# A change to a kernel

A Trainium2 kernel in raw Bass. Each change is traced through the code before it is run; then its result is given, and at the end why.

## The inputs

From the reference program:

~~~python
kernel_name = 'mk_prb_d2_jaxref_r8_f5b2c4'
~~~

The reference program's inputs, by name, type and shape:

~~~text
L0_attn_x: float32 [16, 256, 128]
L0_attn_Wq: float32 [128, 128]
L0_attn_Wk: float32 [128, 128]
L0_attn_Wv: float32 [128, 128]
L0_attn_Wo: float32 [128, 128]
L0_ffn_Wg: float32 [128, 8]
L0_ffn_bg: float32 [8]
L0_ffn_W1: float32 [8, 128, 512]
L0_ffn_b1: float32 [8, 512]
L0_ffn_W2: float32 [8, 512, 128]
L0_ffn_b2: float32 [8, 128]
L1_attn_w_qkv: float32 [128, 384]
L1_attn_w_proj: float32 [128, 128]
L1_attn_b_proj: float32 [128]
L1_ffn_W_r: float32 [128, 128]
L1_ffn_W_k: float32 [128, 128]
L1_ffn_W_v: float32 [128, 128]
L1_ffn_mu_r: float32 [128]
L1_ffn_mu_k: float32 [128]
~~~

## The kernel

This version passes the check below. Parts that the changes do not touch are left out, as marked.

~~~python
from contextlib import ExitStack
import numpy as np
import concourse.bass as bass
from concourse import mybir
P = 128
D = 128
H, DH = 16, 8
B, T = 16, 256
TOK = B * T
NT = TOK // P
GT = 4
NG = NT // GT
NE, HID, TOPK = 8, 512, 2
NC = HID // P
NS = TOK * TOPK // P + NE - 1
EPS_LN, EPS_DEN, EPS_GATE = 1e-5, 1e-6, 1e-8
BIG = 3.0e38
# ... lines 18 to 24 stand in the diff
    _at += _n
NCONST = _at
def constant_table():
    c = np.zeros((P, NCONST), np.float32)
    row, col = np.arange(P)[:, None], np.arange(P)[None, :]
    def put(name, a):
        lo, hi = CONSTS[name]
        c[:, lo:hi] = a
    put("ident", row == col)
# ... lines 34 to 40 stand in the diff
    ang = (np.arange(T, dtype=np.float32)[:, None] * inv[None, :].astype(np.float32)).astype(np.float32)
    cos, sin = np.cos(ang), np.sin(ang)
    cos = np.tile(np.concatenate([cos, cos], 1), (1, 2 * H))
    sin = np.tile(np.concatenate([sin, -sin], 1), (1, 2 * H))
    put("cos", cos.reshape(2, P, 2 * D).transpose(1, 0, 2).reshape(P, -1))
    put("sin", sin.reshape(2, P, 2 * D).transpose(1, 0, 2).reshape(P, -1))
    put("first", NE - np.arange(NE))
    put("tile_no", 1 + np.arange(NT))
    put("pair_no", 2 * row + np.arange(TOPK))
    put("slot_row", TOK * TOPK + 256 + row + P * np.arange(NS))
    return c
def build(nc, x_in, Wq, Wk, Wv, Wo, Wg, bg, W1, b1, W2, b2, w_qkv, w_proj, b_proj, W_r, W_k, W_v,
# ... lines 53 to 55 left out
    ds = bass.ds
    st = ExitStack()
    def sbuf(name, shape, dt=f32):
        return st.enter_context(nc.sbuf_tensor(name, shape, dt))
    def sem(name):
        return st.enter_context(nc.semaphore(name))
# ... lines 62 to 64 left out
    def const(name):
        lo, hi = CONSTS[name]
        return cst[:, lo:hi]
    ident = const("ident")
    x_sb = sbuf("x_sb", [P, NT, D])
    xn = [sbuf(f"xn{p}", [P, GT, D]) for p in range(2)]
# ... lines 71 to 76 left out
    wT = sbuf("wT", [P, 7, P])
    wg_sb = sbuf("wg_sb", [P, NE])
    wqkv2 = sbuf("wqkv2", [P, 3 * D])
    wproj = sbuf("wproj", [P, D])
    mu = sbuf("mu", [P, 2])
# ... lines 82 to 86 left out
    bias3 = sbuf("bias3", [3, NBIAS], bf16)
    ones_bf = sbuf("ones_bf", [P, P], bf16)
# ... lines 89 to 91 left out
    mv = [sbuf(f"mv{p}", [P, GT, 2]) for p in range(2)]
    ve = [sbuf(f"ve{p}", [P, GT]) for p in range(2)]
    rstd = [sbuf(f"rstd{p}", [P, GT]) for p in range(2)]
    mhalf = sbuf("mhalf", [P, GT])
    eps_ln = sbuf("eps_ln", [P, GT])
# ... lines 97 to 127 left out
    hid = [sbuf(f"hid{n}", [P, HID]) for n in range(2)]
    hidT = [sbuf(f"hidT{n}", [P, NC, P]) for n in range(2)]
    outer = [sbuf(f"outer{r}", [P, H * DH * DH])[:, :] for r in range(2)]
    cq = sbuf("cq", [P, H * DH * DH])[:, :]
    att = sbuf("att", [P, 5, D])
# ... lines 133 to 141 stand in the diff
    bias_in, bias_split, bias_rows = sem("bias_in"), sem("bias_split"), sem("bias_rows")
    small_ready, pool_const = sem("small_ready"), sem("pool_const")
    ln_stats, ln_mv, ve_ready, rstd_ready = sem("ln_stats"), sem("ln_mv"), sem("ve_ready"), sem("rstd_ready")
    xn_ready, xT_ps, xT_ready = sem("xn_ready"), sem("xT_ps"), sem("xT_ready")
    xn_saved = [sem("xn_saved0"), sem("xn_saved1")]
    lg_ps, lg_ready, qkv_ps, qkv_raw = sem("lg_ps"), sem("lg_ready"), sem("qkv_ps"), sem("qkv_raw")
    route, gate_in, gate_exp = sem("route"), sem("gate_in"), sem("gate_exp")
    rank_in, rank_ps = sem("rank_in"), sem("rank_ps")
    hot_half = sem("hot_half")
    hot_ready, tab_ps, exp_ready, idx_ready = sem("hot_ready"), sem("tab_ps"), sem("exp_ready"), sem("idx_ready")
    sine_ready, cosine_ready, rot_ready, phi_parts, phi_ready = (
        sem("sine_ready"), sem("cosine_ready"), sem("rot_ready"), sem("phi_parts"), sem("phi_ready"))
    xg_in = [sem(f"xg_in{n}") for n in range(NX)]
    xgT_ps, xgT_ready, up_ps, gelu_ready = sem("xgT_ps"), sem("xgT_ready"), sem("up_ps"), sem("gelu_ready")
    hT_ps, hT_ready, down_ps, ye_ready = sem("hT_ps"), sem("hT_ready"), sem("down_ps"), sem("ye_ready")
    ye_out = [sem(f"ye_out{n}") for n in range(NX)]
    outer_ready, cum_ps, cq_ready, num_ready, y_ready = (
        sem("outer_ready"), sem("cum_ps"), sem("cq_ready"), sem("num_ready"), sem("y_ready"))
    den_ready, rden_ready, yT_ps, yT_ready, o_ps, o_ready, x_attn = (
        sem("den_ready"), sem("rden_ready"), sem("yT_ps"), sem("yT_ready"), sem("o_ps"), sem("o_ready"), sem("x_attn"))
    ITS = NG // 2
    def after_first(it):
        return not (isinstance(it, int) and it == 0)
# ... lines 165 to 167 left out
    def stats1_vector(v, g, p):
        for k in range(GT):
            last = nc.vector.bn_stats(stats[p][:, k, :], x_sb[:, ds(g * GT + k, 1), :])
        last.then_inc(ln_stats, 1)
        wait_alone(v, ln_stats, g + 1)
        for k in range(GT):
            last = nc.vector.bn_aggr(mv[p][:, k, :], stats[p][:, k, :])
        last.then_inc(ln_mv, 1)
    def norm1_vector(v, g, p):
        v.wait_ge(rstd_ready, g + 1)
        if not (isinstance(g, int) and g < 2):
            v.wait_ge(xT_ps, g - 1)
            v.wait_ge(xn_saved[p], (g // 2) * 16)
        for k in range(GT):
            last = nc.vector.tensor_scalar(xn[p][:, k, :], x_sb[:, ds(g * GT + k, 1), :].rearrange("p a d -> p (a d)"),
                                           mv[p][:, k, 0:1], rstd[p][:, k:k + 1], ALU.subtract, ALU.mult)
        last.then_inc(xn_ready, 1)
    def rstd_pool(pool, g, p):
        pool.wait_ge(ln_mv, g + 1)
        nc.gpsimd.tensor_tensor(ve[p][:, :], mv[p][:, :, 1], eps_ln[:, :], ALU.add).then_inc(ve_ready, 1)
        pool.wait_ge(ve_ready, g + 1)
        nc.gpsimd.tensor_tensor(rstd[p][:, :], ve[p][:, :], mhalf[:, :], ALU.pow).then_inc(rstd_ready, 1)
    def xT_tensor(pe, g, p):
        pe.wait_ge(xn_ready, g + 1)
        if not (isinstance(g, int) and g < 2):
            pe.wait_ge(xT_ready, g - 1)
        for k in range(GT):
            last = nc.tensor.transpose(ps[p][:, k * P:(k + 1) * P], xn[p][:, k, :], ident)
        last.then_inc(xT_ps, 1)
    def project1_tensor(pe, g, p):
        pe.wait_ge(xT_ready, g + 1)
        if not (isinstance(g, int) and g < 2):
# ... lines 200 to 210 left out
    def xT_scalar(act, g, p):
# ... lines 212 to 214 left out
        nc.scalar.copy(xT[p][:, :, :].rearrange("p a b -> p (a b)"), ps[p]).then_inc(xT_ready, 1)
# ... lines 216 to 223 left out
    def ahead_by_one(eng, first, then, between=None):
# ... lines 225 to 248 left out
    def xg_transpose(pe, base, s, shared=None):
# ... lines 250 to 256 left out
        nc.tensor.transpose(ps[6][:, 0:P], xg[n][:, :], ident).then_inc(xgT_ps, 1)
# ... lines 258 to 286 left out
    def out_copy(act, base, s):
# ... lines 288 to 291 left out
        nc.scalar.copy(ye[n][:, :], ps[7][:, 0:D]).then_inc(ye_ready, 1)
    def xgT_copy(act, base, s):
# ... lines 294 to 297 left out
        nc.scalar.copy(xgT[p][:, :], ps[6][:, 0:P]).then_inc(xgT_ready, 1)
# ... lines 299 to 304 left out
    def hidT_copy(act, base, s):
# ... lines 306 to 309 left out
        nc.scalar.copy(hidT[p][:, :, :].rearrange("p a b -> p (a b)"), ps[5]).then_inc(hT_ready, 1)
    def expert_scalar(act, base, s, last=NS, between=None):
# ... lines 312 to 323 left out
    def sine(pool, b, p):
# ... lines 325 to 328 left out
        nc.gpsimd.tensor_tensor(rot_e[p][:, :].rearrange("p (t c) -> p t c", t=2), tiles_of(b),
                                const("sin").rearrange("p (t c) -> p t c", t=2), ALU.mult).then_inc(sine_ready, 1)
    def rotary(v, b, p):
        if not (isinstance(b, int) and b < 2):
            v.wait_ge(phi_ready, b - 1)
        nc.vector.tensor_tensor(rot[p][:, :].rearrange("p (t c) -> p t c", t=2), tiles_of(b),
                                const("cos").rearrange("p (t c) -> p t c", t=2), ALU.mult).then_inc(cosine_ready, 1)
# ... lines 336 to 342 left out
    def exp_relu(act, b, p):
        act.wait_ge(rot_ready, b + 1)
        nc.scalar.activation(rot_e[p][:, :], rot[p][:, :], ACT.Exp)
        nc.scalar.activation(rot[p][:, :], rot[p][:, :], ACT.Relu).then_inc(phi_parts, 1)
    def phi(v, b, p):
        v.wait_ge(phi_parts, b + 1)
        nc.vector.scalar_tensor_tensor(out=tiles_of(b), in0=rot_e[p][:, :].rearrange("p (t c) -> p t c", t=2), scalar=1.0,
                                       in1=rot[p][:, :].rearrange("p (t c) -> p t c", t=2),
                                       op0=ALU.min, op1=ALU.add).then_inc(phi_ready, 1)
    def attn_outer(v, b, r):
# ... lines 353 to 359 left out
        nc.vector.tensor_tensor(outer[r].rearrange("p (h d e) -> p h d e", d=DH, e=DH),
                                k.unsqueeze(3).broadcast_to([P, H, DH, DH]),
                                vv.unsqueeze(2).broadcast_to([P, H, DH, DH]), ALU.mult).then_inc(outer_ready, 1)
    def attn_cumsum(pe, b, r):
        i = b * 2 + r
        pe.wait_ge(outer_ready, i + 1)
        if not (isinstance(i, int) and i == 0):
            pe.wait_ge(cq_ready, i * 2)
        for half in range(2):
            cols = slice(half * 512, half * 512 + 512)
            nc.tensor.matmul(ps[half], const("tri_incl"), outer[r][:, cols], start=True, stop=(r == 0))
            if r:
                nc.tensor.matmul(ps[half], const("ones"), outer[0][:, cols], start=False, stop=True)
        last = nc.tensor.matmul(ps[2][:, 0:D], const("tri_incl"), qkv3[:, ds(i, 1), D:2 * D],
                                start=True, stop=(r == 0))
        if r:
            last = nc.tensor.matmul(ps[2][:, 0:D], const("ones"), qkv3[:, ds(i - 1, 1), D:2 * D],
                                    start=False, stop=True)
        last.then_inc(cum_ps, 1)
    def attn_apply(v, b, r):
        i = b * 2 + r
        q = qkv3[:, ds(i, 1), 0:D].rearrange("p a c -> p (a c)")
        v.wait_ge(cum_ps, i + 1)
        nc.vector.tensor_tensor(cqk, ps[2][:, 0:D], q, ALU.mult).then_inc(cq_ready, 1)
        for half in range(2):
            last = nc.vector.tensor_tensor(
                cq[:, half * 512:half * 512 + 512].rearrange("p (c e) -> p c e", e=DH),
                ps[half].rearrange("p (c e) -> p c e", e=DH),
                qkv3[:, ds(i, 1), half * 64:half * 64 + 64].rearrange("p a c -> p (a c)").unsqueeze(2).broadcast_to([P, 64, DH]),
                ALU.mult)
        last.then_inc(cq_ready, 1)
    def attn_divide(v, i):
        v.wait_ge(cq_ready, i * 2 + 1)
        nc.vector.tensor_reduce(den, cqk.rearrange("p (h d) -> p h d", d=DH), AX.X, ALU.add).then_inc(den_ready, 1)
# ... lines 394 to 396 left out
        nc.vector.reciprocal(rden, den).then_inc(rden_ready, 1)
        v.wait_ge(cq_ready, i * 2 + 2)
        nc.vector.tensor_reduce(num.rearrange("p (h e) -> p h e", e=DH),
                                cq.rearrange("p (h d e) -> p h e d", d=DH, e=DH), AX.X, ALU.add).then_inc(num_ready, 1)
        v.wait_ge(num_ready, i + 1)
        v.wait_ge(rden_ready, i + 1)
        if not (isinstance(i, int) and i == 0):
            v.wait_ge(yT_ps, i)
        nc.vector.tensor_tensor(y_tok.rearrange("p (h e) -> p h e", e=DH), num.rearrange("p (h e) -> p h e", e=DH),
                                rden.unsqueeze(2).broadcast_to([P, H, DH]), ALU.mult).then_inc(y_ready, 1)
    def attn_transpose(pe, i, j):
        pe.wait_ge(y_ready, i + 1)
        pe.wait_ge(xgT_ready, j)
        nc.tensor.transpose(ps[6][:, P:2 * P], y_tok, ident).then_inc(yT_ps, 1)
    def attn_project(pe, i, j):
        pe.wait_ge(yT_ready, i + 1)
        pe.wait_ge(ye_ready, j)
        nc.tensor.matmul(ps[7][:, 0:D], yT0, wT[:, 3, :], start=True, stop=True).then_inc(o_ps, 1)
    def attn_yT(act, i):
        act.wait_ge(yT_ps, i + 1)
        if not (isinstance(i, int) and i == 0):
            act.wait_ge(o_ps, i)
        nc.scalar.copy(yT0, ps[6][:, P:2 * P]).then_inc(yT_ready, 1)
    def attn_o(act, i):
        act.wait_ge(o_ps, i + 1)
        if not (isinstance(i, int) and i == 0):
            act.wait_ge(x_attn, i)
        nc.scalar.copy(o_tok, ps[7][:, 0:D]).then_inc(o_ready, 1)
    def attn_add(pool, i):
        pool.wait_ge(o_ready, i + 1)
        nc.gpsimd.tensor_tensor(x_sb[:, i, :], o_tok, x_sb[:, i, :], ALU.add).then_inc(x_attn, 1)
    at = [0]
    def view(n):
# ... lines 430 to 449 stand in the diff
        sem("x1_ready"), sem("ln2_stats"), sem("ln2_mv"), sem("ve2_ready"), sem("rstd2_ready"))
    x1_part = sem("x1_part")
    xn2_ready, xT2_ps, xT2_ready, mu_x, mixed = sem("xn2_ready"), sem("xT2_ps"), sem("xT2_ready"), sem("mu_x"), sem("mixed")
# ... lines 453 to 475 stand in the diff
                last = nc.vector.scalar_tensor_tensor(
                    out=xi, in0=ymoe[p][:, (n * TOPK + k) * D:(n * TOPK + k + 1) * D],
                    scalar=sel[k][:, ds(g * GT + n, 1)], in1=xi, op0=ALU.mult, op1=ALU.add)
            last.then_inc(x1_part if k == 0 else x1_ready, 1)
            wait_alone(v, x1_part if k == 0 else x1_ready, g + 1)
        for n in range(GT):
            last = nc.vector.bn_stats(stats[p][:, n, :], x_sb[:, ds(g * GT + n, 1), :])
        last.then_inc(ln2_stats, 1)
        wait_alone(v, ln2_stats, g + 1)
# ... lines 485 to 651 stand in the diff
    with nc.Block() as block:
        @block.sync
        def _(sp):
            for lo, n, s in ((0, 2 * GT, x_first), (2 * GT, NT - 2 * GT, x_rest)):
                sp.dma_start(x_sb[:, lo:lo + n, :],
                             x_in.rearrange("b t d -> (b t) d").rearrange("(n p) d -> p n d", p=P)[:, lo:lo + n, :]
                             ).then_inc(s, 16)
            def save(it):
                for p in range(2):
                    g = it * 2 + p
                    sp.wait_ge(xn_ready, g + 1)
                    sp.dma_start(xn_dram.rearrange("(n p) d -> p n d", p=P)[:, ds(g * GT, GT), :], xn[p][:, :, :]
                                 ).then_inc(xn_saved[p], 16)
            save(0)
            sp.dma_start(w1_sb[:, :, :], W1.rearrange("e f h -> f e h")).then_inc(late_in, 16)
            sp.dma_start(w2_sb[:, :, :], W2.rearrange("e (c p) f -> p (e c) f", p=P)).then_inc(late_in, 16)
            with sp.Fori(1, ITS) as it:
# ... lines 669 to 687 stand in the diff
            act.dma_start(cst[:, :], consts).then_inc(consts_in, 16)
            for n, w in enumerate((Wq, Wk, Wv, Wo, W_r, W_k, W_v)):
                act.dma_start(w_raw[:, n, :], w).then_inc(wts_in, 16)
            act.dma_start(wg_sb[:, :], Wg).then_inc(wts_in, 16)
            act.dma_start(bias_sp[:, 0:NE * HID // P], b1.rearrange("e h -> (e h)").rearrange("(p c) -> p c", p=P)).then_inc(bias_in, 16)
            act.dma_start(bias_sp[:, NE * HID // P:BIASP // P], b2.rearrange("e h -> (e h)").rearrange("(p c) -> p c", p=P)).then_inc(bias_in, 16)
            act.dma_start(bias_sp[:, BIASP // P:NBIAS // P], b_proj.rearrange("(p c) -> p c", p=P)).then_inc(bias_in, 16)
            act.dma_start(bg_sb[:, :], bg.rearrange("(a e) -> a e", a=1).broadcast_to([P, NE])).then_inc(bias_in, 16)
            act.dma_start(mu[:, 0:1], mu_r.rearrange("(p c) -> p c", p=P)).then_inc(bias_in, 16)
            act.dma_start(mu[:, 1:2], mu_k.rearrange("(p c) -> p c", p=P)).then_inc(bias_in, 16)
            act.dma_start(wqkv2[:, :], w_qkv).then_inc(late_in, 16)
# ... lines 699 to 705 stand in the diff
                for lo, hi in ((0, BIAS2), (BIAS2, BIASP), (BIASP, NBIAS)):
                    act.dma_start(bias3[n:n + 1, lo:hi].rearrange("a (p c) -> a p c", p=P),
                                  bias_part[:, n, lo // P:hi // P]).then_inc(bias_rows, 16)
            act.wait_ge(gate_in, 1)
            nc.scalar.activation(rt[3][:, :, :], rt[3][:, :, :], ACT.Exp).then_inc(gate_exp, 1)
# ... lines 711 to 713 left out
            def step(b, base, s, p):
                i = b * 2 + s // 2
                after = s % 2 == 1 and not (isinstance(i, int) and i == 0)
# ... lines 717 to 719 left out
                if s == 2 and not (isinstance(b, int) and b > B - 2):
# ... lines 721 to 724 left out
            with act.Fori(1, NFULL // 2 - 1) as bb:
# ... lines 726 to 730 left out
                    step(b, b * SPI, s, b % 2)
            j = NFULL * SPI
            expert_scalar(act, 0, j, between=lambda: attn_yT(act, NT - 1))
            attn_o(act, NT - 1)
# ... lines 735 to 748 stand in the diff
            nc.gpsimd.memset(eps_ln[:, :], EPS_LN).then_inc(pool_const, 1)
            pool.wait_ge(pool_const, 2)
            def rs(it):
                for p in range(2):
                    rstd_pool(pool, it * 2 + p, p)
            rs(0)
            with pool.Fori(1, ITS) as it:
# ... lines 756 to 760 left out
            for p in range(2):
                pool.wait_ge(xn_saved[p], 16 * ITS)
            for j in range(AHEAD):
                gather(pool, j)
            for j in range(NS):
                if j + AHEAD < NS:
                    gather(pool, j + AHEAD)
                scatter(pool, j)
                if j % SPI == SPI - 2 and j // SPI < NFULL:
                    if j // SPI + 2 < B:
# ... lines 771 to 781 stand in the diff
            pe.wait_ge(wts_in, 16 * 8)
            for n in range(7):
                last = nc.tensor.transpose(ps[4 + n // 4][:, (n % 4) * P:(n % 4 + 1) * P], w_raw[:, n, :], ident)
            last.then_inc(wT_ps, 1)
            pe.wait_ge(wT_ready, 2)
# ... lines 787 to 789 left out
            pe.wait_ge(lg_ready, NG)
            nc.tensor.matmul(ps[0][:, 0:NT * NE], tri_bf[:, :], m_bf[:, :, :].rearrange(flat), start=True, stop=False)
            nc.tensor.matmul(ps[0][:, 0:NT * NE], ones_bf[:, :], cex_bf[:, :, :].rearrange(flat), start=False, stop=True)
            nc.tensor.matmul(ps[1][:, 0:NE], ones_bf[:, :], cin_bf[:, :], start=True, stop=True).then_inc(rank_ps, 1)
# ... lines 794 to 803 left out
            with pe.Fori(1, ITS) as it:
# ... lines 805 to 811 left out
            def expert(reg, j):
                pe.reg_load(reg, slot_exp[0:1, ds(j, 1)])
# ... lines 814 to 825 left out
            def step(b, base, s):
                i = b * 2 + s // 2
                if s % 2 == 0:
                    o = i - 1 if not (isinstance(i, int) and i < 2) else None
                    expert_tensor(base, s, yT=o, o=o, between=lambda: attn_cumsum(pe, b, s // 2))
                elif isinstance(i, int) and i == 0:
# ... lines 832 to 839 left out
            with pe.Fori(1, NFULL) as b:
                for s in range(SPI):
                    step(b, b * SPI, s)
            j = NFULL * SPI
            expert_tensor(0, j, yT=NT - 1, o=NT - 1, between=lambda: attn_transpose(pe, NT - 1, j + 4))
            attn_project(pe, NT - 1, j + 1)
            expert_tensor(0, j + 1, yT=NT, o=NT)
# ... lines 847 to 860 stand in the diff
            v.wait_ge(consts_in, 16)
            nc.vector.tensor_copy(ones_bf[:, :], const("ones"))
            nc.vector.tensor_copy(tri_bf[:, :], const("tri_excl"))
            nc.vector.tensor_copy(iota_bf[:, :], const("iota")).then_inc(small_ready, 1)
# ... lines 865 to 867 left out
            TS(one_mu[:, :], mu[:, :], -1.0, 1.0, ALU.mult, ALU.add)
# ... lines 869 to 882 left out
            def per_tile(a):
                return a.unsqueeze(2).broadcast_to([P, NT, NE])
            def per_expert(a):
                return a.unsqueeze(1).broadcast_to([P, NT, NE])
            def row(n):
# ... lines 888 to 890 left out
            v.wait_ge(lg_ready, NG)
            done(TT(logits, lg[:, :, :], per_expert(bg_sb[:, :]), ALU.add))
            cur = logits
            for k in range(TOPK):
                done(RED(row(k), cur, AX.X, ALU.max))
                done(TT(A3[0], cur, per_tile(row(k)), ALU.is_equal))
                done(TT(A3[0], A3[0], per_expert(const("first")), ALU.mult))
                done(RED(row(2), A3[0], AX.X, ALU.max))
                done(TT(oh[k][:, :, :], per_expert(const("first")), per_tile(row(2)), ALU.is_equal))
                if k == 0:
                    TT(A3[3], logits, per_tile(row(0)), ALU.subtract).then_inc(gate_in, 1)
                    done(nc.vector.scalar_tensor_tensor(out=A3[1], in0=oh[0][:, :, :], scalar=-BIG, in1=logits,
                                                        op0=ALU.mult, op1=ALU.add))
                    cur = A3[1]
            done(TT(A3[0], oh[0][:, :, :], oh[1][:, :, :], ALU.add))
            nc.vector.tensor_copy(m_bf[:, :, :], A3[0])
            a, b_, sh = 0, 1, 1
            while sh < NT:
                nc.vector.tensor_copy(rt[b_][:, 0:sh, :], rt[a][:, 0:sh, :])
                done(TT(rt[b_][:, sh:, :], rt[a][:, sh:, :], rt[a][:, 0:NT - sh, :], ALU.add))
# ... lines 911 to 914 left out
            done(TS(e8[:, 0, :], ps[1][:, 0:NE], float(P - 1), None, ALU.add))
# ... lines 916 to 919 left out
            for sh in (1, 2, 4):
                nc.vector.tensor_copy(e8[:, b2_, 0:sh], e8[:, a_, 0:sh])
                done(TT(e8[:, b2_, sh:], e8[:, a_, sh:], e8[:, a_, 0:NE - sh], ALU.add))
# ... lines 923 to 936 left out
            def onehots(it):
                for p in range(2):
# ... lines 939 to 949 left out
                    for k in range(TOPK):
                        TT(hot_val[p][:, 0, k, :, :], hot_hi[p][:, k, :, :],
                           const("tile_no")[:, ds(g * GT, GT)].unsqueeze(2).broadcast_to([P, GT, NS]), ALU.mult)
                        last = TS(hot_val[p][:, 1, k, :, :], hot_hi[p][:, k, :, :], const("pair_no")[:, k:k + 1], None, ALU.mult)
                    last.then_inc(hot_ready, 1)
            onehots(0)
            with v.Fori(1, ITS) as it:
                onehots(it)
            done(TT(cmp8[:, :, :], const("iota")[:, 0:NS].unsqueeze(2).broadcast_to([P, NS, NE]),
                    ends.unsqueeze(1).broadcast_to([P, NS, NE]), ALU.is_ge))
            done(RED(tab[:, 0, :], cmp8[:, :, :], AX.X, ALU.add))
            done(TS(tab[:, 0, :], tab[:, 0, :], float(NE - 1), None, ALU.min))
            nc.vector.tensor_copy(slot_exp[:, :], tab[:, 0, :]).then_inc(exp_ready, 1)
            v.wait_ge(tab_ps, NG)
            done(TS(tab[:, 1, :], ps[2][:, 0:NS], float(2 * P), -float(2 * P), ALU.mult, ALU.add))
            TS(tab[:, 3, :], ps[2][:, 0:NS], 0.0, None, ALU.is_equal)
            done(TT(tab[:, 2, :], ps[2][:, NS:2 * NS], tab[:, 1, :], ALU.add))
            done(TT(tab[:, 3, :], tab[:, 3, :], const("slot_row"), ALU.mult))
            done(TT(tab[:, 3, :], tab[:, 3, :], tab[:, 2, :], ALU.add))
# ... lines 969 to 973 left out
            RED(row(5), A3[3], AX.X, ALU.add)
            TT(A3[1], A3[3], oh[0][:, :, :], ALU.mult)
            done(TT(A3[2], A3[3], oh[1][:, :, :], ALU.mult))
            RED(row(6), A3[1], AX.X, ALU.add)
            RED(row(7), A3[2], AX.X, ALU.add)
            done(nc.vector.reciprocal(row(8), row(5)))
            TT(row(6), row(6), row(8), ALU.mult)
            done(TT(row(7), row(7), row(8), ALU.mult))
            done(nc.vector.scalar_tensor_tensor(out=row(9), in0=row(6), scalar=EPS_GATE, in1=row(7), op0=ALU.add, op1=ALU.add))
            done(nc.vector.reciprocal(row(10), row(9)))
            TT(sel[0][:, :], row(6), row(10), ALU.mult)
            done(TT(sel[1][:, :], row(7), row(10), ALU.mult))
# ... lines 986 to 1005 left out
            with v.Fori(1, B // 2 - 1) as bb:
                for p in range(2):
                    batch(bb * 2 + p, p, 2)
            batch(B - 2, 0, 1)
            batch(B - 1, 1, 0)
# ... lines 1011 to 1031 stand in the diff
        'L1_ffn_W_k', 'L1_ffn_W_v', 'L1_ffn_mu_r', 'L1_ffn_mu_k']
def kernel(**inputs):
    import concourse.bacc as _bacc
    from concourse.bass_utils import run_bass_kernel_spmd as _run
    nc = _bacc.Bacc("TRN2", target_bir_lowering=False, num_devices=1)
    arrays, args = {}, []
    for name in _INS:
        a = np.ascontiguousarray(inputs[name])
# ... lines 1040 to 1043 left out
    out = nc.dram_tensor("out_0", (B, T, D), mybir.dt.float32, kind="ExternalOutput").ap()
# ... lines 1045 to 1047 left out
~~~

## The check

Each version is built for the chip and then run in the instruction-level simulator with its race detector on. The run must end, and the outputs must be finite and agree with the reference within bounds. A version can fail by a data race, a semaphore race, a deadlock, NaN or inf, wrong values, a read of memory that it has not written, or a refusal by the build. The simulator fills memory that was never written with NaN and refuses most reads of bytes that still belong to an earlier tile.

## Change 1, to the kernel above

~~~diff
--- before.py
+++ after.py
@@ -18,7 +18,7 @@
 BIAS2, BIASP, NBIAS = NE * HID, NE * HID + NE * D, NE * HID + NE * D + D
 CONSTS = {}
 _at = 0
-for _name, _n in (("ident", P), ("tri_incl", P), ("tri_excl", P), ("ones", P), ("head_block", P),
+for _name, _n in (("ident", P), ("tri_incl", P), ("tri_excl", P), ("ones", P), ("head_mask", P + H),
                   ("iota", P), ("cos", 2 * 2 * P), ("sin", 2 * 2 * P), ("first", NE), ("tile_no", NT),
                   ("pair_no", TOPK), ("slot_row", NS)):
     CONSTS[_name] = (_at, _at + _n)
@@ -34,7 +34,7 @@
     put("tri_incl", row <= col)
     put("tri_excl", row < col)
     put("ones", 1.0)
-    put("head_block", row // DH == col // DH)
+    put("head_mask", np.concatenate([row // DH == col // DH, row // DH == np.arange(H)[None, :]], 1))
     put("iota", col + 0 * row)
     half = DH // 2
     inv = np.float32(10000.0) ** (-np.arange(half, dtype=np.float32) / np.float32(half))
@@ -133,9 +133,8 @@
     cqk, num, y_tok, yT0, o_tok = (att[:, n, :] for n in range(5))
     dens = sbuf("dens", [P, 2, H])
     den, rden = dens[:, 0, :], dens[:, 1, :]
-    ps = [st.enter_context(nc.psum_tensor(f"bank{n}", [P, 512], f32)) for n in range(8)]
-    for n in range(8):
-        ps[n] = ps[n][:, :]
+    ps_all = st.enter_context(nc.psum_tensor("banks", [P, 8 * 512], f32))
+    ps = [ps_all[:, n * 512:(n + 1) * 512] for n in range(8)]
     consts_in, wts_in, late_in = sem("consts_in"), sem("wts_in"), sem("late_in")
     x_first, x_rest = sem("x_first"), sem("x_rest")
     wT_ps, wT_ready = sem("wT_ps"), sem("wT_ready")
@@ -430,20 +429,23 @@
         at[0] += n
         return qkv[:, at[0] - n:at[0]]
     GP = GT * P
+    DA = D + H
     ymoe = [view(GT * TOPK * D) for _ in range(2)]
     xT2 = [view(2 * (T + 1)) for _ in range(2)]
     mix_t = [[view(GP) for _ in range(2)] for _ in range(2)]
     e_q, r_q, phi_q = view(GP), view(GP), view(GP)
     e_k, r_k, phi_k = view(GP), view(GP), view(GP)
-    v_aug = view(GT * (D + 1))
-    kvm = view(2 * D)
-    skm = view(2 * D)
-    rcp = view(GP)
+    v_aug = view(GT * DA).rearrange("p (n c) -> p n c", c=DA)
+    kvm = view(2 * DA).rearrange("p (b c) -> p b c", c=DA)
+    rcp = view(GT * H).rearrange("p (n h) -> p n h", h=H)
+    y1 = view(GP)
     yT1 = view(GP)
-    e_r, sig = view(GP), view(GP)
-    k_act = view(GP)
+    tanh_r = view(GP)
+    k_relu, k_act = view(GP), view(GP)
     res = [outer[p][:, 0:GP] for p in range(2)]
     assert at[0] <= NT * 3 * D
+    kv_bank = ps_all[:, 2 * 512:4 * 512].rearrange("p (n c) -> p n c", c=2 * D)
+    nd_bank = ps_all[:, 6 * 512:8 * 512].rearrange("p (n c) -> p n c", c=256)
     g_exp = sem("g_exp")
     y_in = [sem("y_in0"), sem("y_in1")]
     x1_ready, ln2_stats, ln2_mv, ve2_ready, rstd2_ready = (
@@ -453,23 +455,27 @@
     q_ps, kv_ps, r_ps, kf_ps = sem("q_ps"), sem("kv_ps"), sem("r_ps"), sem("kf_ps")
     qparts, kparts, v_ready = sem("qparts"), sem("kparts"), sem("v_ready")
     phiq_ready, phik_ready, kact_ready = sem("phiq_ready"), sem("phik_ready"), sem("kact_ready")
-    KV_ps, KV_ready, nd_ps, rcp_ready, yT1_ready = sem("KV_ps"), sem("KV_ready"), sem("nd_ps"), sem("rcp_ready"), sem("yT1_ready")
-    er_ready, sig_parts, vf_ps, pr_ps = sem("er_ready"), sem("sig_parts"), sem("vf_ps"), sem("pr_ps")
-    out_parts, res_ready = sem("out_parts"), sem("res_ready")
+    relu_ready = sem("relu_ready")
+    KV_ps, KV_ready, nd_ps, rcp_ready, y1_ready = sem("KV_ps"), sem("KV_ready"), sem("nd_ps"), sem("rcp_ready"), sem("y1_ready")
+    yT1_ps, yT1_ready = sem("yT1_ps"), sem("yT1_ready")
+    tanh_ready, vf_ps, pr_ps = sem("tanh_ready"), sem("vf_ps"), sem("pr_ps")
+    ffn_ready, rest_ready, res_ready = sem("ffn_ready"), sem("rest_ready"), sem("res_ready")
     out_done = [sem("out_done0"), sem("out_done1")]
     pads = sem("pads")
-    def late(g):
-        return not isinstance(g, int)
-    def load_y(sp, it, p):
-        g = it * 2 + p
-        if late(it):
+    def from_(g, n):
+        return not isinstance(g, int) or g >= n
+    def till(g, n):
+        return not isinstance(g, int) or g <= n
+    def x1_of(g):
+        return x_sb[:, ds(g * GT, GT), :].rearrange("p a c -> p (a c)")
+    def load_y(sp, g, p):
+        if from_(g, 2):
             sp.wait_ge(x1_ready, g - 1)
         sp.dma_start(ymoe[p].rearrange("p (n c) -> p n c", n=GT),
                      y_dram[0:TOK * TOPK, :].rearrange("(n p k) d -> p n (k d)", p=P, k=TOPK)[:, ds(g * GT, GT), :]
                      ).then_inc(y_in[p], 16)
-    def front_vector(v, it, p):
-        g = it * 2 + p
-        v.wait_ge(y_in[p], (it + 1) * 16)
+    def combine(v, g, p):
+        v.wait_ge(y_in[p], (g // 2 + 1) * 16)
         for k in range(TOPK):
             for n in range(GT):
                 xi = x_sb[:, ds(g * GT + n, 1), :].rearrange("p a c -> p (a c)")
@@ -485,167 +491,234 @@
         for n in range(GT):
             last = nc.vector.bn_aggr(mv[p][:, n, :], stats[p][:, n, :])
         last.then_inc(ln2_mv, 1)
-    def norm2_vector(v, it, p):
-        g = it * 2 + p
+    def rstd2(pool, g, p):
+        pool.wait_ge(ln2_mv, g + 1)
+        nc.gpsimd.tensor_tensor(ve[p][:, :], mv[p][:, :, 1], eps_ln[:, :], ALU.add).then_inc(ve2_ready, 1)
+        pool.wait_ge(ve2_ready, g + 1)
+        nc.gpsimd.tensor_tensor(rstd[p][:, :], ve[p][:, :], mhalf[:, :], ALU.pow).then_inc(rstd2_ready, 1)
+    def norm2(v, g, p):
         v.wait_ge(rstd2_ready, g + 1)
-        if late(it):
+        if from_(g, 2):
             v.wait_ge(xT2_ps, g - 1)
         for n in range(GT):
             last = nc.vector.tensor_scalar(xn[p][:, n, :], x_sb[:, ds(g * GT + n, 1), :].rearrange("p a c -> p (a c)"),
                                            mv[p][:, n, 0:1], rstd[p][:, n:n + 1], ALU.subtract, ALU.mult)
         last.then_inc(xn2_ready, 1)
+    def xT2_transpose(pe, g, p):
+        pe.wait_ge(xn2_ready, g + 1)
+        if from_(g, 2):
+            pe.wait_ge(yT1_ready, g - 1)
+        elif g == 1:
+            pe.wait_ge(xT2_ready, 1)
+        for n in range(GT):
+            last = nc.tensor.transpose(ps[1][:, n * P:(n + 1) * P], xn[p][:, n, :], ident)
+        last.then_inc(xT2_ps, 1)
     def xT2_of(p):
         return xT2[p].rearrange("p (b t) -> p b t", t=T + 1)
-    def mix_vector(v, it, p):
-        g = it * 2 + p
+    def xT2_copy(act, g, p):
+        act.wait_ge(xT2_ps, g + 1)
+        if from_(g, 2):
+            act.wait_ge(q_ps, g - 1)
+            act.wait_ge(mixed, g - 1)
+        nc.scalar.copy(xT2_of(p)[:, :, 1:T + 1], ps[1].rearrange("p (b t) -> p b t", t=T)).then_inc(xT2_ready, 1)
+        act.wait_ge(xT2_ready, g + 1)
+        if from_(g, 2):
+            act.wait_ge(kf_ps, g - 1)
+        for m in range(2):
+            last = nc.scalar.activation(mix_t[p][m].rearrange("p (b t) -> p b t", t=T), xT2_of(p)[:, :, 1:T + 1],
+                                        ACT.Copy, scale=mu[:, m:m + 1])
+        last.then_inc(mu_x, 1)
+    def mix(v, g, p):
         v.wait_ge(mu_x, g + 1)
         for m in range(2):
             t = mix_t[p][m].rearrange("p (b t) -> p b t", t=T)
             last = nc.vector.scalar_tensor_tensor(out=t, in0=xT2_of(p)[:, :, 0:T], scalar=one_mu[:, m:m + 1],
                                                   in1=t, op0=ALU.mult, op1=ALU.add)
         last.then_inc(mixed, 1)
-    def back_vector(v, it, p):
-        g = it * 2 + p
+    def phi_k_vector(v, g):
         v.wait_ge(kparts, g + 1)
+        if from_(g, 1):
+            v.wait_ge(KV_ps, g)
         nc.vector.scalar_tensor_tensor(out=phi_k, in0=e_k, scalar=1.0, in1=r_k, op0=ALU.min, op1=ALU.add
                                        ).then_inc(phik_ready, 1)
+    def phi_q_vector(v, g):
         v.wait_ge(qparts, g + 1)
+        if from_(g, 1):
+            v.wait_ge(nd_ps, g)
         nc.vector.scalar_tensor_tensor(out=phi_q, in0=e_q, scalar=1.0, in1=r_q, op0=ALU.min, op1=ALU.add
                                        ).then_inc(phiq_ready, 1)
-        v.wait_ge(kf_ps, g + 1)
-        nc.vector.tensor_scalar(k_act, ps[5], 0.0, None, ALU.max).then_inc(kact_ready, 1)
-        v.wait_ge(kact_ready, g * 2 + 1)
-        nc.vector.tensor_tensor(k_act, k_act, k_act, ALU.mult).then_inc(kact_ready, 1)
-        v.wait_ge(er_ready, g + 1)
-        nc.vector.tensor_scalar(sig, e_r, 1.0, None, ALU.add).then_inc(sig_parts, 1)
+    def square_keys(v, g):
+        v.wait_ge(relu_ready, g + 1)
+        if from_(g, 1):
+            v.wait_ge(vf_ps, g)
+        nc.vector.tensor_tensor(k_act, k_relu, k_relu, ALU.mult).then_inc(kact_ready, 1)
+    def mask_KV(v, g):
         v.wait_ge(KV_ps, g + 1)
-        for b in range(2):
-            nc.vector.tensor_tensor(kvm[:, b * D:(b + 1) * D], ps[0][:, b * 256:b * 256 + D], const("head_block"), ALU.mult)
-            last = nc.vector.tensor_scalar(skm[:, b * D:(b + 1) * D], const("head_block"), ps[0][:, b * 256 + D:b * 256 + D + 1],
-                                           None, ALU.mult)
-        last.then_inc(KV_ready, 1)
-        v.wait_ge(sig_parts, g * 2 + 1)
-        nc.vector.reciprocal(sig, sig).then_inc(sig_parts, 1)
+        if from_(g, 1):
+            v.wait_ge(nd_ps, g)
+        nc.vector.tensor_tensor(kvm, ps[0].rearrange("p (b c) -> p b c", b=2)[:, :, 0:DA],
+                                const("head_mask").unsqueeze(1).broadcast_to([P, 2, DA]), ALU.mult
+                                ).then_inc(KV_ready, 1)
+    def divide(v, g):
         v.wait_ge(nd_ps, g + 1)
-        nc.vector.reciprocal(rcp, ps[6]).then_inc(rcp_ready, 1)
+        nc.vector.reciprocal(rcp, nd_bank[:, :, D:DA]).then_inc(rcp_ready, 1)
         v.wait_ge(rcp_ready, g + 1)
-        nc.vector.tensor_tensor(yT1, ps[1], rcp, ALU.mult).then_inc(yT1_ready, 1)
+        if from_(g, 1):
+            v.wait_ge(yT1_ps, g)
+        nc.vector.tensor_tensor(y1.rearrange("p (n h d) -> p n h d", h=H, d=DH),
+                                nd_bank[:, :, 0:D].rearrange("p n (h d) -> p n h d", d=DH),
+                                rcp.unsqueeze(3).broadcast_to([P, GT, H, DH]), ALU.mult).then_inc(y1_ready, 1)
+    def ffn(v, g, p):
         v.wait_ge(vf_ps, g + 1)
-        v.wait_ge(sig_parts, g * 2 + 2)
-        if late(it):
-            v.wait_ge(out_done[p], it * 16)
-        nc.vector.tensor_tensor(res[p], ps[2], sig, ALU.mult).then_inc(out_parts, 1)
-        v.wait_ge(out_parts, g * 2 + 1)
-        nc.vector.tensor_tensor(res[p], res[p], x_sb[:, ds(g * GT, GT), :].rearrange("p a c -> p (a c)"),
-                                ALU.add).then_inc(out_parts, 1)
-        v.wait_ge(out_parts, g * 2 + 2)
+        v.wait_ge(tanh_ready, g + 1)
+        if from_(g, 2):
+            v.wait_ge(out_done[p], g // 2 * 16)
+        nc.vector.scalar_tensor_tensor(out=res[p], in0=tanh_r, scalar=1.0, in1=ps[5], op0=ALU.add, op1=ALU.mult
+                                       ).then_inc(ffn_ready, 1)
+    def add_x1(pool, g, p):
+        pool.wait_ge(ffn_ready, g + 1)
+        nc.gpsimd.tensor_tensor(res[p], res[p], x1_of(g), ALU.add).then_inc(rest_ready, 1)
+    def finish(v, g, p):
+        v.wait_ge(rest_ready, g + 1)
         v.wait_ge(pr_ps, g + 1)
-        nc.vector.tensor_tensor(res[p], ps[3], res[p], ALU.add).then_inc(res_ready, 1)
-    def front_scalar(act, it, p):
-        g = it * 2 + p
-        act.wait_ge(xT2_ps, g + 1)
-        if late(it):
-            act.wait_ge(kv_ps, g - 1)
-            act.wait_ge(mixed, g - 1)
-        nc.scalar.copy(xT2_of(p)[:, :, 1:T + 1], ps[7].rearrange("p (b t) -> p b t", t=T)).then_inc(xT2_ready, 1)
-        act.wait_ge(xT2_ready, g + 1)
-        if late(it):
-            act.wait_ge(kf_ps, g - 1)
-        for m in range(2):
-            last = nc.scalar.activation(mix_t[p][m].rearrange("p (b t) -> p b t", t=T), xT2_of(p)[:, :, 1:T + 1],
-                                        ACT.Copy, scale=mu[:, m:m + 1])
-        last.then_inc(mu_x, 1)
-    def back_scalar(act, it, p):
-        g = it * 2 + p
-        notfirst = late(it) or p
+        nc.vector.tensor_tensor(res[p], ps[6], res[p], ALU.add).then_inc(res_ready, 1)
+    def k_scalar(act, g):
         act.wait_ge(kv_ps, g + 1)
-        if notfirst:
+        if from_(g, 1):
             act.wait_ge(phik_ready, g)
             act.wait_ge(KV_ps, g)
-        for hf in range(2):
-            kk = ps[2 + hf].rearrange("p (n c) -> p n c", c=2 * D)
-            nc.scalar.activation(e_k[:, hf * 256:hf * 256 + 256].rearrange("p (n c) -> p n c", c=D), kk[:, :, 0:D], ACT.Exp)
-            last = nc.scalar.activation(r_k[:, hf * 256:hf * 256 + 256].rearrange("p (n c) -> p n c", c=D), kk[:, :, 0:D], ACT.Relu)
-        last.then_inc(kparts, 1)
-        for hf in range(2):
-            kk = ps[2 + hf].rearrange("p (n c) -> p n c", c=2 * D)
-            last = nc.scalar.copy(v_aug.rearrange("p (n c) -> p n c", c=D + 1)[:, hf * 2:hf * 2 + 2, 0:D], kk[:, :, D:2 * D])
-        last.then_inc(v_ready, 1)
+        nc.scalar.activation(e_k.rearrange("p (n c) -> p n c", c=D), kv_bank[:, :, 0:D], ACT.Exp)
+        nc.scalar.activation(r_k.rearrange("p (n c) -> p n c", c=D), kv_bank[:, :, 0:D], ACT.Relu).then_inc(kparts, 1)
+        nc.scalar.copy(v_aug[:, :, 0:D], kv_bank[:, :, D:2 * D]).then_inc(v_ready, 1)
+    def q_scalar(act, g):
         act.wait_ge(q_ps, g + 1)
-        if notfirst:
+        if from_(g, 1):
             act.wait_ge(phiq_ready, g)
-        nc.scalar.activation(e_q, ps[1], ACT.Exp)
-        nc.scalar.activation(r_q, ps[1], ACT.Relu).then_inc(qparts, 1)
+        nc.scalar.activation(e_q, ps[7], ACT.Exp)
+        nc.scalar.activation(r_q, ps[7], ACT.Relu).then_inc(qparts, 1)
+    def yT1_copy(act, g):
+        act.wait_ge(yT1_ps, g + 1)
+        if from_(g, 1):
+            act.wait_ge(pr_ps, g)
+        nc.scalar.copy(yT1, ps[1]).then_inc(yT1_ready, 1)
+    def keys_scalar(act, g):
+        act.wait_ge(kf_ps, g + 1)
+        if from_(g, 1):
+            act.wait_ge(kact_ready, g)
+        nc.scalar.activation(k_relu, ps[5], ACT.Relu).then_inc(relu_ready, 1)
+    def gate_scalar(act, g):
         act.wait_ge(r_ps, g + 1)
-        if notfirst:
-            act.wait_ge(sig_parts, g * 2 - 1)
-        nc.scalar.activation(e_r, ps[4], ACT.Exp, scale=-1.0).then_inc(er_ready, 1)
-    def front_tensor(pe, it, p):
-        g = it * 2 + p
-        pe.wait_ge(xn2_ready, g + 1)
-        if late(it) or p:
-            pe.wait_ge(xT2_ready, g)
+        if from_(g, 1):
+            act.wait_ge(ffn_ready, g)
+        nc.scalar.activation(tanh_r, ps[4], ACT.Tanh, scale=0.5).then_inc(tanh_ready, 1)
+    def qkv_tensor(pe, g, p):
+        pe.wait_ge(xT2_ready, g + 1)
+        if from_(g, 1):
+            pe.wait_ge(v_ready, g)
         for n in range(GT):
-            last = nc.tensor.transpose(ps[7][:, n * P:(n + 1) * P], xn[p][:, n, :], ident)
-        last.then_inc(xT2_ps, 1)
-    def back_tensor(pe, it, p):
-        g = it * 2 + p
-        notfirst = late(it) or p
-        pe.wait_ge(xT2_ready, g + 1)
-        if notfirst:
-            pe.wait_ge(res_ready, g)
-        for n in range(GT):
-            last = nc.tensor.matmul(ps[2 + n // 2][:, (n % 2) * 256:(n % 2) * 256 + 256],
-                                    xT2_of(p)[:, n // 2, 1 + (n % 2) * P:1 + (n % 2) * P + P],
+            last = nc.tensor.matmul(kv_bank[:, n, :], xT2_of(p)[:, n // 2, 1 + (n % 2) * P:1 + (n % 2) * P + P],
                                     wqkv2[:, D:3 * D], start=True, stop=True)
         last.then_inc(kv_ps, 1)
-        if notfirst:
-            pe.wait_ge(yT1_ready, g)
-        nc.tensor.matmul(ps[1], wqkv2[:, 0:D], xT2_of(p)[:, :, 1:T + 1], start=True, stop=True).then_inc(q_ps, 1)
+        if from_(g, 1):
+            pe.wait_ge(y1_ready, g)
+        nc.tensor.matmul(ps[7], wqkv2[:, 0:D], xT2_of(p)[:, :, 1:T + 1], start=True, stop=True).then_inc(q_ps, 1)
+    def y1_transpose(pe, g):
+        pe.wait_ge(y1_ready, g + 1)
+        for n in range(GT):
+            last = nc.tensor.transpose(ps[1][:, n * P:(n + 1) * P], y1[:, n * P:(n + 1) * P], ident)
+        last.then_inc(yT1_ps, 1)
+    def rk_tensor(pe, g, p):
         pe.wait_ge(mixed, g + 1)
-        if notfirst:
-            pe.wait_ge(er_ready, g)
+        if from_(g, 1):
+            pe.wait_ge(tanh_ready, g)
         for n in range(GT):
             last = nc.tensor.matmul(ps[4][:, n * P:(n + 1) * P], mix_t[p][0][:, n * P:(n + 1) * P], wT[:, 4, :],
                                     start=True, stop=True)
         last.then_inc(r_ps, 1)
-        if notfirst:
-            pe.wait_ge(kact_ready, g * 2 - 1)
+        if from_(g, 1):
+            pe.wait_ge(ffn_ready, g)
         nc.tensor.matmul(ps[5], wT[:, 5, :], mix_t[p][1], start=True, stop=True).then_inc(kf_ps, 1)
+    def project2_tensor(pe, g):
+        pe.wait_ge(yT1_ready, g + 1)
+        for n in range(GT):
+            o = ps[6][:, n * P:(n + 1) * P]
+            nc.tensor.matmul(o, yT1[:, n * P:(n + 1) * P], wproj[:, :], start=True, stop=False)
+            last = nc.tensor.matmul(o, ones_bf[0:3, :], bias3[:, BIASP:BIASP + D], start=False, stop=True)
+        last.then_inc(pr_ps, 1)
+    def KV_tensor(pe, g):
         pe.wait_ge(phik_ready, g + 1)
         pe.wait_ge(v_ready, g + 1)
-        if notfirst:
+        if from_(g, 1):
             pe.wait_ge(KV_ready, g)
         for b in range(2):
             for r in range(2):
                 n = 2 * b + r
-                last = nc.tensor.matmul(ps[0][:, b * 256:b * 256 + D + 1], phi_k[:, n * D:(n + 1) * D],
-                                        v_aug[:, n * (D + 1):(n + 1) * (D + 1)], start=(r == 0), stop=(r == 1))
+                last = nc.tensor.matmul(ps[0][:, b * 256:b * 256 + DA], phi_k[:, n * D:(n + 1) * D],
+                                        v_aug[:, n, :], start=(r == 0), stop=(r == 1))
         last.then_inc(KV_ps, 1)
-        pe.wait_ge(kact_ready, g * 2 + 2)
+    def values_tensor(pe, g):
+        pe.wait_ge(kact_ready, g + 1)
         for n in range(GT):
-            last = nc.tensor.matmul(ps[2][:, n * P:(n + 1) * P], k_act[:, n * P:(n + 1) * P], wT[:, 6, :],
+            last = nc.tensor.matmul(ps[5][:, n * P:(n + 1) * P], k_act[:, n * P:(n + 1) * P], wT[:, 6, :],
                                     start=True, stop=True)
         last.then_inc(vf_ps, 1)
+    def nd_tensor(pe, g):
         pe.wait_ge(KV_ready, g + 1)
         pe.wait_ge(phiq_ready, g + 1)
-        for b in range(2):
-            cols = slice(b * T, b * T + T)
-            nc.tensor.matmul(ps[1][:, cols], kvm[:, b * D:(b + 1) * D], phi_q[:, cols], start=True, stop=True)
-            last = nc.tensor.matmul(ps[6][:, cols], skm[:, b * D:(b + 1) * D], phi_q[:, cols], start=True, stop=True)
+        if from_(g, 1):
+            pe.wait_ge(res_ready, g)
+        for n in range(GT):
+            last = nc.tensor.matmul(nd_bank[:, n, 0:DA], phi_q[:, n * P:(n + 1) * P], kvm[:, n // 2, :],
+                                    start=True, stop=True)
         last.then_inc(nd_ps, 1)
-        pe.wait_ge(yT1_ready, g + 1)
-        for n in range(GT):
-            o = ps[3][:, n * P:(n + 1) * P]
-            nc.tensor.matmul(o, yT1[:, n * P:(n + 1) * P], wproj[:, :], start=True, stop=False)
-            last = nc.tensor.matmul(o, ones_bf[0:3, :], bias3[:, BIASP:BIASP + D], start=False, stop=True)
-        last.then_inc(pr_ps, 1)
-    def rstd2(pool, it, p):
-        g = it * 2 + p
-        pool.wait_ge(ln2_mv, g + 1)
-        nc.gpsimd.tensor_tensor(ve[p][:, :], mv[p][:, :, 1], eps_ln[:, :], ALU.add).then_inc(ve2_ready, 1)
-        pool.wait_ge(ve2_ready, g + 1)
-        nc.gpsimd.tensor_tensor(rstd[p][:, :], ve[p][:, :], mhalf[:, :], ALU.pow).then_inc(rstd2_ready, 1)
+    def group_tensor(pe, g, p):
+        qkv_tensor(pe, g, p)
+        if from_(g, 1):
+            y1_transpose(pe, g - 1)
+        rk_tensor(pe, g, p)
+        if till(g, NG - 2):
+            xT2_transpose(pe, g + 1, 1 - p)
+        if from_(g, 1):
+            project2_tensor(pe, g - 1)
+        KV_tensor(pe, g)
+        values_tensor(pe, g)
+        nd_tensor(pe, g)
+    def group_vector(v, g, p):
+        if till(g, NG - 2):
+            norm2(v, g + 1, 1 - p)
+        if till(g, NG - 3):
+            combine(v, g + 2, p)
+        phi_k_vector(v, g)
+        square_keys(v, g)
+        phi_q_vector(v, g)
+        if from_(g, 1):
+            finish(v, g - 1, 1 - p)
+        mask_KV(v, g)
+        if till(g, NG - 2):
+            mix(v, g + 1, 1 - p)
+        ffn(v, g, p)
+        divide(v, g)
+    def group_scalar(act, g, p):
+        k_scalar(act, g)
+        if from_(g, 1):
+            yT1_copy(act, g - 1)
+        q_scalar(act, g)
+        keys_scalar(act, g)
+        gate_scalar(act, g)
+        if till(g, NG - 2):
+            xT2_copy(act, g + 1, 1 - p)
+    def group_pool(pool, g, p):
+        if till(g, NG - 3):
+            rstd2(pool, g + 2, p)
+        add_x1(pool, g, p)
+    def groups(eng, group):
+        for g in range(2):
+            group(eng, g, g)
+        with eng.Fori(1, ITS - 1) as it:
+            for p in range(2):
+                group(eng, it * 2 + p, p)
+        for g in range(NG - 2, NG):
+            group(eng, g, g % 2)
     NFULL = NT // 2
     SPI = 4
     TAIL = NS - NFULL * SPI
@@ -669,19 +742,18 @@
                 save(it)
             for n in range(NX):
                 sp.wait_ge(ye_out[n], 16 * len(range(n, NS, NX)))
-            load_y(sp, 0, 0)
-            load_y(sp, 0, 1)
-            def save_out(it, p):
-                g = it * 2 + p
+            for g in range(2):
+                load_y(sp, g, g)
+            def save_out(g, p):
                 sp.wait_ge(res_ready, g + 1)
                 sp.dma_start(out.rearrange("b t d -> (b t) d").rearrange("(n p) d -> p n d", p=P)[:, ds(g * GT, GT), :],
                              res[p].rearrange("p (n d) -> p n d", n=GT)).then_inc(out_done[p], 16)
             with sp.Fori(1, ITS) as it:
                 for p in range(2):
-                    load_y(sp, it, p)
-                    save_out(it - 1, p)
+                    load_y(sp, it * 2 + p, p)
+                    save_out((it - 1) * 2 + p, p)
             for p in range(2):
-                save_out(ITS - 1, p)
+                save_out(NG - 2 + p, p)
                 sp.wait_ge(out_done[p], 16 * ITS)
         @block.scalar
         def _(act):
@@ -699,7 +771,8 @@
             act.dma_start(wproj[:, :], w_proj).then_inc(late_in, 16)
             act.wait_ge(wT_ps, 1)
             nc.scalar.copy(wT[:, 0:4, :].rearrange("p a b -> p (a b)"), ps[4]).then_inc(wT_ready, 1)
-            nc.scalar.copy(wT[:, 4:7, :].rearrange("p a b -> p (a b)"), ps[5][:, 0:3 * P]).then_inc(wT_ready, 1)
+            nc.scalar.copy(wT[:, 4:6, :].rearrange("p a b -> p (a b)"), ps[5][:, 0:2 * P])
+            nc.scalar.activation(wT[:, 6, :], ps[5][:, 2 * P:3 * P], ACT.Copy, scale=0.5).then_inc(wT_ready, 1)
             ahead_by_one(act, xT_scalar, project1_scalar)
             act.wait_ge(bias_split, 5)
             for n in range(3):
@@ -735,14 +808,8 @@
             for j in range(j + 1, NS):
                 expert_scalar(act, 0, j)
             act.wait_ge(pads, 3)
-            front_scalar(act, 0, 0)
-            front_scalar(act, 0, 1)
-            back_scalar(act, 0, 0)
-            back_scalar(act, 0, 1)
-            with act.Fori(1, ITS) as it:
-                for p in range(2):
-                    front_scalar(act, it, p)
-                    back_scalar(act, it, p)
+            xT2_copy(act, 0, 0)
+            groups(act, group_scalar)
         @block.gpsimd
         def _(pool):
             nc.gpsimd.memset(mhalf[:, :], -0.5).then_inc(pool_const, 1)
@@ -771,11 +838,9 @@
                         sine(pool, j // SPI + 2, j // SPI % 2)
                 if j % 2 and j // 2 - 1 in range(NT):
                     attn_add(pool, j // 2 - 1)
-            for p in range(2):
-                rstd2(pool, 0, p)
-            with pool.Fori(1, ITS) as it:
-                for p in range(2):
-                    rstd2(pool, it, p)
+            for g in range(2):
+                rstd2(pool, g, g)
+            groups(pool, group_pool)
         @block.tensor
         def _(pe):
             pe.wait_ge(consts_in, 16)
@@ -847,14 +912,10 @@
             for j in range(j + 2, NS):
                 expert_tensor(0, j)
             pe.wait_ge(pads, 3)
-            front_tensor(pe, 0, 0)
-            front_tensor(pe, 0, 1)
-            back_tensor(pe, 0, 0)
-            back_tensor(pe, 0, 1)
-            with pe.Fori(1, ITS) as it:
-                for p in range(2):
-                    front_tensor(pe, it, p)
-                    back_tensor(pe, it, p)
+            xT2_transpose(pe, 0, 0)
+            groups(pe, group_tensor)
+            y1_transpose(pe, NG - 1)
+            project2_tensor(pe, NG - 1)
         @block.vector
         def _(v):
             TT, TS, RED = nc.vector.tensor_tensor, nc.vector.tensor_scalar, nc.vector.tensor_reduce
@@ -1011,21 +1072,13 @@
             v.wait_ge(x_attn, NT)
             for p in range(2):
                 nc.vector.memset(xT2_of(p)[:, :, 0:1], 0.0).then_inc(pads, 1)
-            nc.vector.memset(v_aug.rearrange("p (n c) -> p n c", c=D + 1)[:, :, D:D + 1], 1.0).then_inc(pads, 1)
-            for p in range(2):
-                front_vector(v, 0, p)
-            for p in range(2):
-                norm2_vector(v, 0, p)
-            for p in range(2):
-                mix_vector(v, 0, p)
-            for p in range(2):
-                back_vector(v, 0, p)
-            with v.Fori(1, ITS) as it:
-                for p in range(2):
-                    front_vector(v, it, p)
-                    norm2_vector(v, it, p)
-                    mix_vector(v, it, p)
-                    back_vector(v, it, p)
+            nc.vector.memset(v_aug[:, :, D:DA], 1.0).then_inc(pads, 1)
+            combine(v, 0, 0)
+            norm2(v, 0, 0)
+            combine(v, 1, 1)
+            mix(v, 0, 0)
+            groups(v, group_vector)
+            finish(v, NG - 1, 1)
     return st
 _INS = ['L0_attn_x', 'L0_attn_Wq', 'L0_attn_Wk', 'L0_attn_Wv', 'L0_attn_Wo', 'L0_ffn_Wg', 'L0_ffn_bg', 'L0_ffn_W1',
         'L0_ffn_b1', 'L0_ffn_W2', 'L0_ffn_b2', 'L1_attn_w_qkv', 'L1_attn_w_proj', 'L1_attn_b_proj', 'L1_ffn_W_r',
~~~

### Trace

1. The diff in order.
   - Constants: "head_block" (128 columns) becomes "head_mask" (144).
   - PSUM: eight bank tensors become one `ps_all` of 8 * 512 fp32, with `ps[n]` as slices.
   - Views over `qkv`: `v_aug`, `kvm` reshaped to DA = 144; `skm`, `e_r`, `sig` go; `y1`, `tanh_r`, `k_relu` come. `kv_bank` covers banks 2-3 and `nd_bank` banks 6-7.
   - Semaphores: `relu_ready`, `y1_ready`, `yT1_ps`, `tanh_ready`, `ffn_ready`, `rest_ready` are new; `er_ready`, `sig_parts`, `out_parts` go.
   - `load_y`, `combine`, `rstd2`, `norm2`, `mix` take g; the back stage is split into many functions.
   - `group_tensor`, `group_vector`, `group_scalar`, `group_pool` and `groups` set a software pipeline.
   - SP: `load_y` and `save_out` take g, in the same loop as before.
   - ACT: `wT[:, 6, :]` is scaled by 0.5. All engine tails now use `groups`.

2. Sizes. TOK = 4096, NT = 32, NG = 8, ITS = 4. Views in columns: `ymoe` 2048, `xT2` 1028, `mix_t` 2048, six of 512 are 3072, `v_aug` 576, `kvm` 288, `rcp` 64, five of 512 are 2560. The sum is 11684, against the assert's 32 * 3 * 128 = 12288, so it holds. `ps_all` is 16 KiB per partition, exactly the eight banks. Each matmul output stays in one bank: `nd_bank[:, n, 0:DA]` starts at 0 or 256 in bank 6 or 7, and `kv_bank[:, n, :]` is half a bank.

3. Operand legality. `add_x1` on GpSimd takes `res[p]` and `x1_of(g)`, both SBUF, so the rule that GpSimd cannot touch PSUM is met. `ffn`, `finish`, `mask_KV` and `divide` each take at most one PSUM tensor. New names: `v_aug[:, :, D:DA]` is set to 1.0 under `pads`, and PE waits `pads` 3; `y1` is written by `divide` before `y1_transpose`, which waits `y1_ready`.

4. Arithmetic. `tanh_r = tanh(r/2)`, then `(tanh_r + 1) * ps[5]`, with `W_v` scaled by 0.5: that equals sigmoid times the value. The head mask's last 16 columns applied to phi_k sums give per-head denominators in columns 128..143, read as `nd_bank[:, :, D:DA]`. The values agree.

5. Could bank 1 be overwritten before ACT reads it? `y1_transpose(g - 1)` follows `qkv_tensor(g)`, which waits `xT2_ready, g + 1`, so the xT2 copy is done. `xT2_transpose(g + 1)` waits `yT1_ready, g`, so that copy is done as well; for g + 1 = 1 it waits `xT2_ready, 1`. Closed.

6. Banks 6 and 7. `ps[7]` gets q after `y1_ready, g`, when `divide(g - 1)` has read both banks. `project2_tensor(g - 1)` on bank 6 comes later in the same queue. `nd_tensor(g)` waits `phiq_ready, g + 1` (q read) and `res_ready, g` (`finish(g - 1)` has read bank 6). Bank 5: `values_tensor` waits `kact_ready`, which follows `relu_ready`; the next `kf` waits `ffn_ready, g`. Bank 0 waits `KV_ready, g`. Its two accumulation groups run one after the other, so the second start clears only the `has_written` bits of finished work, not its data. No conflict appears.

7. SP against VectorE: can every `load_y` be issued in time? SP issues `load_y(0)`, `load_y(1)`, then in `sp.Fori(1, ITS)`:
   `load_y(sp, it * 2 + p, p)` then `save_out((it - 1) * 2 + p, p)`.
   The order is load 2, save 0, load 3, save 1, load 4, save 2, and so on. `save_out(0)` begins with `sp.wait_ge(res_ready, g + 1)`, that is `res_ready >= 1`, on the SP queue. Load 3 cannot be issued until that wait passes.

8. Where is `res_ready` incremented? Only in `finish`: `nc.vector.tensor_tensor(res[p], ps[6], res[p], ALU.add).then_inc(res_ready, 1)`. `finish` is called in `group_vector` as `finish(v, g - 1, 1 - p)` for g >= 1, and once after `groups`. The first call is `finish(0)`, in `group_vector(1)`.

9. VectorE by hand. Before `groups`: `combine(0)` needs `y_in[0] >= 16`, `norm2(0)`, `combine(1)` needs `y_in[1] >= 16`, `mix(0)`. Both loads were issued, so these pass and `x1_ready` reaches 2.
   - `group_vector(0)`: `norm2(1)`, then `combine(2)`, which waits `y_in[0] >= (2 // 2 + 1) * 16 = 32`. Load 2 waits `x1_ready >= 1`, already met, so it arrives. The rest of group 0 has no wait on SP.
   - `group_vector(1)`: `norm2(2)`, then `combine(3)`, since `till(1, 5)` is true. It waits `y_in[1] >= (3 // 2 + 1) * 16 = 32`.
   `y_in[1]` holds 16 from load 1. The other 16 come from load 3.

10. Does anything break that chain? Load 3 stands behind `save_out(0)` on SP, which waits `res_ready >= 1`. That needs `finish(0)`, which stands in `group_vector(1)` after `combine(3)`, on the same VectorE queue. `combine(3)` waits for load 3. No other engine issues a `y_in` or `res_ready` increment. The old code ran `back_vector(0, ...)` before the looped `front_vector` of group 2, so its saves could complete before the later loads were needed; the new lookahead by two groups moved `combine` ahead while the SP order stayed.

11. Do other engines deadlock first, or does progress up to there hold? PE group 0: `xT2_transpose(1)` needs `xn2_ready` 2 from `norm2(1)`, at the head of `group_vector(0)`. Pool has issued `rstd2(0)` and `rstd2(1)`, and `group_pool(0)` issues `rstd2(2)` after `ln2_mv` 3 from `combine(2)`. `divide(0)` follows `nd_ps` 1, which needs `phiq_ready` 1 and `KV_ready` 1, both from earlier lines of group 0. So group 0 ends and VectorE does reach `combine(3)`. A further look at group 2: `combine(4)` likewise needs load 4, behind `save_out(1)`, behind `finish(1)`; the same cycle would recur.

12. Weighing. The remaining access most open to doubt is bank 6 shared by nd and the projection, and step 6 closes it with `res_ready, g` and `y1_ready, g`. The cycle of step 10 does not depend on timing: SP waits for `res_ready` 1 and VectorE waits for `y_in[1]` 32, each held behind the other. The forecast is a hang in the layer-1 pipeline at group 1.

Verdict before the run: it deadlocks (chance of passing: 3 in 100).

### Result

The version deadlocked.

~~~text
DeadlockException: Deadlock detected!
simulate(): machine quiescent with 20 timeline(s) still parked — deadlock:
  core 0 I-1729: parked on SemWait { wait: SyncWait { sync_type: semaphore, id: 173, ant_name: Some("ln2_mv"), wait_mode: sem_ge_imm, wait_value: Some(4), wait_reg: None }, receive_overhead_ns: 35 }
  core 0 I-3316: parked on SemWait { wait: SyncWait { sync_type: semaphore, id: 190, ant_name: Some("phik_ready"), wait_mode: sem_ge_imm, wait_value: Some(2), wait_reg: None }, receive_overhead_ns: 12 }
  core 0 I-4644: parked on SemWait { wait: SyncWait { sync_type: semaphore, id: 170, ant_name: Some("y_in1"), wait_mode: sem_ge_imm, wait_value: Some(32), wait_reg: None }, receive_overhead_ns: 7 }
[cut]
~~~

## Trying a fix

Steps 7 to 10 found the reported fault: VectorE stands in `combine(3)` at `y_in1` >= 32, whose second 16 come from load 3 behind `save_out(0)`. `ln2_mv` 4 (GpSimd, `rstd2(3)`) and `phik_ready` 2 (PE, `KV_tensor(1)`) trail it; the list is cut. Printed code also lacks `yT1_copy` for group 7, needed by `project2_tensor(NG - 1)`.

~~~diff
--- before.py
+++ after.py
@@ -743,16 +743,18 @@
             for n in range(NX):
                 sp.wait_ge(ye_out[n], 16 * len(range(n, NS, NX)))
-            for g in range(2):
-                load_y(sp, g, g)
+            for g in range(3):
+                load_y(sp, g, g % 2)
             def save_out(g, p):
                 sp.wait_ge(res_ready, g + 1)
                 sp.dma_start(out.rearrange("b t d -> (b t) d").rearrange("(n p) d -> p n d", p=P)[:, ds(g * GT, GT), :],
                              res[p].rearrange("p (n d) -> p n d", n=GT)).then_inc(out_done[p], 16)
-            with sp.Fori(1, ITS) as it:
+            with sp.Fori(1, ITS - 1) as it:
                 for p in range(2):
-                    load_y(sp, it * 2 + p, p)
+                    load_y(sp, it * 2 + p + 1, 1 - p)
                     save_out((it - 1) * 2 + p, p)
+            load_y(sp, NG - 1, 1)
+            for g in range(NG - 4, NG):
+                save_out(g, g % 2)
             for p in range(2):
-                save_out(NG - 2 + p, p)
                 sp.wait_ge(out_done[p], 16 * ITS)
         @block.scalar
@@ -811,4 +813,5 @@
             xT2_copy(act, 0, 0)
             groups(act, group_scalar)
+            yT1_copy(act, NG - 1)
         @block.gpsimd
         def _(pool):
~~~

SP now issues loads 0 to 3 before `save_out(0)`, then one load before each save through load 7, so `combine(g + 2)` never waits behind the save of group g - 1. Each load still waits for `x1_ready`, so `ymoe` is free. Eight loads and eight saves remain. The added `yT1_copy` brings `yT1_ready` to 8 for the last projection. The remaining risk is a race or wrong value in later groups that the early stop hid. Chance of passing: 85 in 100.

The patched version passed the check.

The pass confirms that the patched program ends with agreeing values in the simulator; it was not run on a chip. The circular wait of SP and VectorE and the missing last `yT1_copy` are both cured with the two-group lookahead kept, though no run tested the ACT line alone. The forecast's "Each load still waits for `x1_ready`" is false for loads 0 and 1: `load_y` waits only under `from_(g, 2)`. Saves 0 to 4 now each queue behind one load more; saves 5 to 7 stood behind all eight loads before as well.

## Why change 1 failed

The reported hang comes from one rule: a queue must not hold a load behind a save that cannot go until the load's consumer has run. Here `finish(0)` stands after `combine(3)` on VectorE. A second rule is broken at the last group: a wait for a count needs increments that add up to it. Before, VectorE finished groups 0 and 1 before it needed load 2, and from then on each group before it needed the next group's load, and VectorE wrote `yT1` itself in every `back_vector`. A chip would hang too: the Trainium skill's hang-debugging page lists unsatisfiable semaphore waits among the usual causes of a kernel hang.

The trace in hindsight. The forecast was right, and by the reported cause. Steps 7 to 10 decided it, and step 11's progress through group 0 fits the wait at 32. Step 1 is loose in "All engine tails now use `groups`": SP keeps its own loop, as step 1's SP line itself says. The column sum 11684 recounts correctly.

The trace missed the last trip of ACT against PE: seven `yT1_copy` calls, for groups 0 to 6, against a wait for 8. The first run stopped at group 1, so the failure itself settles nothing on steps 4 to 6. The pass of the patched version, which leaves the lines they read unchanged, bears them out.

To carry over. When a software pipeline moves a consumer of loads ahead of the step that frees a save, replay the load queue's order against it, and count each per-group increment to the last group, after the loop as well as in it.
